# A change to a kernel

A Trainium2 kernel in raw Bass. Each change is traced through the code before it is run; then its result is given, and at the end why.

## The inputs

From the reference program:

~~~python
kernel_name = 'mk_conv_preact_d1_conv_nchw256_f8da57'
_drawn_inputs = setup_inputs
def setup_inputs(seed: int = 0):
    np.random.seed(seed)
    _w = jnp.asarray
    def _rec_inputs():
        import jax
        import jax.numpy as jnp
        _gk = jax.random.key(seed)
        x = 7.22e-05 + 1 * jax.random.normal(jax.random.fold_in(_gk, 1), (8, 256, 64, 64), jnp.float32)
        return x
    x = _rec_inputs()
    def _L0_conv_setup():
        import jax, jax.numpy as jnp
        import numpy as np
        H = 8
        DK = 64
        L = 64
        BN_EPS = 1e-05
        def calc_reindexing_tensor(l, Lr):
            x = jnp.arange(l)[:, None, None]
            i = jnp.arange(l)[None, :, None]
            r = jnp.arange(-(Lr - 1), Lr)[None, None, :]
            return ((i - x == r) & (jnp.abs(i - x) <= Lr)).astype(jnp.float32)
        key = jax.random.key(seed)
        ks = jax.random.split(key, 6)
        b, c, x, y = (8, 256, 64, 64)
        dim_hidden = H * DK
        return {'img': jax.random.normal(ks[0], (b, c, x, y), jnp.float32), 'w_qkv': jax.random.normal(ks[1], (dim_hidden * 3, c), jnp.float32) * 0.02, 'w_out': jax.random.normal(ks[2], (c, dim_hidden), jnp.float32) * 0.02, 'b_out': jnp.zeros((c,), jnp.float32), 'rel_rows': jax.random.normal(ks[3], (2 * L - 1, DK), jnp.float32), 'rel_columns': jax.random.normal(ks[4], (2 * L - 1, DK), jnp.float32), 'bn_gamma': jnp.ones((DK,), jnp.float32), 'bn_beta': jnp.zeros((DK,), jnp.float32)}
    _L0_conv_all = _L0_conv_setup()
    _L0_conv_in = {k: v for k, v in _L0_conv_all.items() if k in ('w_qkv', 'w_out', 'b_out', 'rel_rows', 'rel_columns', 'bn_gamma', 'bn_beta', )}
    del _L0_conv_all
    return {
        "x": x,
        "L0_conv_w_qkv": _L0_conv_in["w_qkv"],
        "L0_conv_w_out": _L0_conv_in["w_out"],
        "L0_conv_b_out": _L0_conv_in["b_out"],
        "L0_conv_rel_rows": _L0_conv_in["rel_rows"],
        "L0_conv_rel_columns": _L0_conv_in["rel_columns"],
        "L0_conv_bn_gamma": _L0_conv_in["bn_gamma"],
        "L0_conv_bn_beta": _L0_conv_in["bn_beta"],
    }
def setup_inputs(seed=0):
    import zlib
    import numpy as np
    out = dict(_drawn_inputs(seed))
    spreads = {'L0_conv_b_out': (0.0, 0.8), 'L0_conv_bn_gamma': (1.0, 0.2), 'L0_conv_bn_beta': (0.0, 0.1)}
    factors = {}
    for name, (base, spread) in spreads.items():
        noise = np.random.default_rng([zlib.crc32(name.encode()), seed]).standard_normal(out[name].shape)
        drawn = base * np.exp(spread * noise) if base else spread * noise
        out[name] = jnp.asarray(drawn.astype(out[name].dtype))
    for name, factor in factors.items():
        out[name] = (out[name] * factor).astype(out[name].dtype)
    return out
~~~

## The kernel

This version passes the check below. Parts that the changes do not touch are left out, as marked.

~~~python
from contextlib import ExitStack
import concourse.bass as bass
from concourse import mybir
F32 = mybir.dt.float32
F16 = mybir.dt.float16
ALU = mybir.AluOpType
ACT = mybir.ActivationFunctionType
AX = mybir.AxisListType
P = 128
GN_EPS = 1e-5
BN_EPS = 1e-5
TINY = 1e-30
BANKS = 5
BANK = 512
YST = 2
YB = 4
XB = 2
def attention_kernel(nc, x, w_qkv_t, w_out_t, b_out, rel_rows_t, rel_cols_t, gamma, beta,
                     ident_in, group_in, parity_in, out):
    NB, C, H, W = x.shape
    CC = C // P
    DK = rel_rows_t.shape[0]
    HID = w_out_t.shape[0]
    HP = HID // P
    PIX = H * W
    HALF = W // 2
    NT = NB * HP
    NREL = 2 * W - 1
# ... lines 29 to 31 left out
    q_dram = nc.dram_tensor("q_scratch", (NT, 2, DK, 2, 2, H * HALF), F16, kind="Internal").ap()
    y_dram = nc.dram_tensor("y_scratch", (NT, 2, HALF, 2, DK, H), F32, kind="Internal").ap()
    c_dram = nc.dram_tensor("ctx_scratch", (NT, P, DK), F32, kind="Internal").ap()
    TERMS = ((0, 0), (0, 1), (1, 0))
    KV, Q, SX, YH = 16, 8, 8, 8
    def turn_of(first=False, final=False):
        order = [("kv", 0, i) for i in range(KV)] if first else []
        for hp in range(HP):
# ... lines 40 to 53 left out
    NF = len(loop_turn)
    SHIFT = len(first_turn) - NF
    assert NF % BANKS == 0
    def at(b, key):
        if isinstance(b, int) and b == 0:
            return first_turn.index(key)
        kind, hp, i = key
        order = final_turn if isinstance(b, int) and b == NB - 1 else loop_turn
# ... lines 62 to 64 left out
    with ExitStack() as top:
        def sb(name, shape, dt, c=top):
            return c.enter_context(nc.sbuf_tensor(name, list(shape), dt))
        def ps(name, shape, c=top):
            return c.enter_context(nc.psum_tensor(name, list(shape), F32))
        def sem(name, c=top):
            return c.enter_context(nc.semaphore(name))
        bank = ps("bank", [P, BANKS, BANK])
        ctx_ps = ps("ctx_ps", [P, BANK])
        small_ps = ps("small_ps", [P, BANK])
        gn_ps = ps("gn_ps", [P, BANK])
        scale_all = sb("scale_all", [P, 4], F32)
        inv_all = sb("inv_all", [P, 4], F32)
        factors = sb("factors", [P, 4], F32)
        rc_both = sb("rc_both", [P, P], F16)
        rc_rest = sb("rc_rest", [P, P], F16)
        ones = sb("ones", [P, P], F32)
# ... lines 82 to 94 left out
        with ExitStack() as st, nc.Block() as block:
# ... lines 96 to 107 left out
            def _(sp):
                sp.dma_start(w_f[:, :, :], w_qkv_t.rearrange("(a p) n -> p a n", p=P)).then_inc(s_ld, 16)
                sp.dma_start(wo_f[:, :, :], w_out_t.rearrange("(a p) n -> p a n", p=P)).then_inc(s_ld, 16)
                sp.dma_start(ident[:, :], ident_in[:, :]).then_inc(s_ld, 16)
                sp.dma_start(group[:, :], group_in[:, :]).then_inc(s_ld, 16)
                sp.dma_start(parity[:, :], parity_in[:, :]).then_inc(s_ld, 16)
                for g in range(2):
                    sp.dma_start(rel_in[g * 64:g * 64 + 64, 0, :], rel_rows_t[:, :]).then_inc(s_ld, 16)
                    sp.dma_start(rel_in[g * 64:g * 64 + 64, 1, :], rel_cols_t[:, :]).then_inc(s_ld, 16)
                for c in range(CC):
                    sp.dma_start(x_f[:, c, :], x_chunks[0, c]).then_inc(x_in, 16)
                sp.wait_ge(s_ld, 144)
            @block.gpsimd
            def _(pool):
                pool.wait_ge(s_mx, 4)
                pool.partition_all_reduce(scale_all[:, :], mx[:, :], P, bass.bass_isa.ReduceOp.max).then_inc(s_all, 1)
                pool.memset(minus_half[:, :], -0.5).then_inc(s_all, 1)
            @block.vector
            def _(dve):
                dve.memset(rr_f[:, :], 0.0).then_inc(s_zero, 1)
                dve.memset(rc_rest[:, :], 0.0).then_inc(s_zero, 1)
                dve.memset(ones[:, :], 1.0)
                dve.memset(acc[:, :], 0.0)
                dve.wait_ge(s_ld, 144)
                dve.tensor_tensor(fold[:, :], ident[:, 0:DK], ident[:, DK:P], ALU.add)
                dve.wait_ge(s_zero, 2)
                for g in range(2):
                    s = slice(g * 64, g * 64 + 64)
                    dve.tensor_copy(rr_f[s, g:2 * NREL:2], rel_in[s, 0, :]).then_inc(s_zero, 1)
                dve.wait_ge(s_zero, 4)
                for n, t in enumerate((w_f[:, :, :], rr_f[:, :], rel_in[:, 1, :], wo_f[:, :, :])):
                    axis = AX.XY if n in (0, 3) else AX.X
                    dve.tensor_reduce(mx[:, n:n + 1], t, axis, ALU.max,
                                      apply_absolute_value=True).then_inc(s_mx, 1)
                dve.wait_ge(s_all, 1)
                dve.tensor_scalar(scale_all[:, :], scale_all[:, :], TINY, None, ALU.max).then_inc(s_sc, 1)
                dve.wait_ge(s_sc, 1)
                dve.reciprocal(inv_all[:, :], scale_all[:, :]).then_inc(s_sc, 1)
                dve.tensor_tensor(factors[:, 1:2], scale_all[:, 0:1], scale_all[:, 0:1], ALU.mult).then_inc(s_sc, 1)
                dve.tensor_tensor(factors[:, 2:3], scale_all[:, 0:1], scale_all[:, 2:3], ALU.mult).then_inc(s_sc, 1)
                dve.wait_ge(s_sc, 4)
                dve.tensor_tensor(factors[:, 0:1], scale_all[:, 0:1], inv_all[:, 2:3], ALU.mult).then_inc(s_sc, 1)
                dve.tensor_tensor(factors[:, 1:2], factors[:, 1:2], scale_all[:, 1:2], ALU.mult).then_inc(s_sc, 1)
                dve.tensor_tensor(factors[:, 2:3], factors[:, 2:3], scale_all[:, 3:4], ALU.mult).then_inc(s_sc, 1)
                for k, (src, hi, lo) in enumerate(((w_f[:, :, :], w_hi[:, :, :], w_lo[:, :, :]),
                                                   (rr_f[:, :], rr_hi[:, :], rr_lo[:, :]))):
                    dve.wait_ge(s_hi, k + 1)
                    dve.scalar_tensor_tensor(lo, src, inv_all[:, k:k + 1], hi,
                                             ALU.mult, ALU.subtract).then_inc(s_sc, 1)
                dve.wait_ge(s_hi, 3)
                dve.scalar_tensor_tensor(rc_rest[0:64, 0:NREL], rel_in[0:64, 1, :], inv_all[0:64, 2:3],
                                         rc_both[0:64, 0:NREL], ALU.mult, ALU.subtract).then_inc(s_sc, 1)
                dve.wait_ge(s_sc, 10)
            @block.scalar
            def _(act):
                act.wait_ge(s_sc, 2)
                for k, (src, hi) in enumerate(((w_f[:, :, :], w_hi[:, :, :]), (rr_f[:, :], rr_hi[:, :]),
                                               (rel_in[:, 1, :], rc_both[:, 0:NREL]))):
                    act.activation(hi, src, ACT.Copy, scale=inv_all[:, k:k + 1]).then_inc(s_hi, 1)
        with p1, nc.Block() as block:
# ... lines 168 to 172 left out
            VW = P + 2
# ... lines 174 to 196 left out
            filled = sem("filled", p1)
            hi_done = sem("hi_done", p1)
            freed = sem("freed", p1)
# ... lines 200 to 222 left out
            init = sem("init", p1)
            NXC = 4
            XC = PIX // NXC
            NBN = 16 + 1 + 2 + 2 + 1 + 4 + 2
            def evacuated(b, key):
                return at(b, key) + (BANKS + 1)
# ... lines 229 to 233 left out
            def turns(eng, turn):
                turn(0, first_turn)
                with eng.Fori(1, NB - 1) as b:
                    turn(b, loop_turn)
                turn(NB - 1, final_turn)
# ... lines 239 to 258 left out
                def turn(b, order):
                    if order is not final_turn:
                        sp.wait_ge(x_lo_done, (b + 1) * (CC * NXC))
                        load_x(b + 1)
                    for hp in range(HP):
                        before = order is not first_turn or hp > 0
                        if before:
                            for i in range(4):
                                store_y(b, hp - 1, i)
                            store_context(b * HP + (hp - 1))
                            for i in range(4, YH - 1):
                                store_y(b, hp - 1, i)
                        sp.wait_ge(freed, evacuated(b, ("q", hp, Q - 1)))
                        for part, src in enumerate((q_hi, q_lo)):
                            for g in range(2):
                                sp.dma_start(q_dram[b * HP + hp].rearrange("l d h g n -> l g d h n")[part, g],
                                             src[g * 64:g * 64 + 64, :, :, :, :].rearrange("p h a y x -> p h (a y x)")
                                             ).then_inc(q_st, 16)
                        if before:
                            store_y(b, hp - 1, YH - 1)
                    if order is final_turn:
                        for i in range(YH):
                            store_y(b, HP - 1, i)
                        store_context(b * HP + (HP - 1))
# ... lines 283 to 289 left out
            def _(pe):
# ... lines 291 to 314 left out
                def turn(b, order):
                    for n, (kind, hp, i) in enumerate(order):
                        N = at(b, (kind, hp, i))
# ... lines 318 to 378 left out
                def split_x(nth, piece):
                    act.wait_ge(x_norm, nth * 8 + piece * CC + 1)
                    s = slice(piece * XC, piece * XC + XC)
                    act.activation(x_hi[:, 0, s], x_f[:, 0, s], ACT.Copy).then_inc(x_hi_a, 1)
# ... lines 383 to 443 left out
            def _(dve):
# ... lines 445 to 515 left out
                def turn(b, order):
                    for n, (kind, hp, i) in enumerate(order):
# ... lines 518 to 568 left out
                        for h, j in chain(order, n):
                            th = b * HP + h
                            if j == 2:
                                dve.wait_ge(small, th * 2 + 1)
                                dve.tensor_reduce(colmax[:, :], small_ps[:, 0:P], AX.X, ALU.max,
                                                  negate=True).then_inc(max_done, 1)
                                dve.wait_ge(max_done, th * 3 + 1)
                                dve.tensor_scalar(diag[:, :], ident[:, :], colmax[:, 0:1], None,
                                                  ALU.mult).then_inc(max_done, 1)
                            if j == 5:
                                dve.wait_ge(small, th * 2 + 2)
                                dve.wait_ge(shifted_b, th * 2)
                                dve.tensor_copy(negmax[:, :], small_ps[:, P:2 * P]).then_inc(max_done, 1)
                            if 6 <= j < 8:
                                if j == 6:
# ... lines 584 to 598 left out
            @block.gpsimd
            def _(pool):
                def split_x(nth, j):
                    pool.wait_ge(x_hi_b, nth * NXC + (j + 1))
                    s = slice(j * XC, j * XC + XC)
                    pool.tensor_tensor(x_lo[:, 1, s], x_f[:, 1, s], x_hi[:, 1, s], ALU.subtract).then_inc(x_lo_done, 1)
                def gn_power(nth):
                    pool.wait_ge(bn_done, nth * NBN + 26)
                    pool.tensor_tensor(rstd[:, :], rstd[:, :], minus_half[:, 0:CC], ALU.pow).then_inc(gn_root, 1)
                gn_power(0)
                for j in range(NXC):
                    split_x(0, j)
                def shift(t, j):
                    if j == 2:
                        pool.wait_ge(max_done, t * 3 + 3)
                    kk = k_f[:, 8 * j:8 * j + 8, :]
                    pool.tensor_tensor(kk, kk, negmax[:, :].unsqueeze(1).to_broadcast([P, 8, P]),
                                       ALU.add).then_inc(shifted_b, 1)
                def split_p(t, j):
                    pool.wait_ge(p_hi_done, t * 4 + (j + 1))
                    s = slice(8 * j, 8 * j + 8)
                    pool.tensor_tensor(p_lo[:, s, :], k_f[:, s, :], p_hi[:, s, :],
                                       ALU.subtract).then_inc((p_lo_a, p_lo_b)[j // 2], 1)
                def turn(b, order):
                    for n, (kind, hp, i) in enumerate(order):
                        if (kind, hp, i) == ("yh", 1, YH - 1) and order is not final_turn:
                            gn_power(b + 1)
                        for h, j in chain(order, n):
                            if 6 <= j < 8:
                                shift(b * HP + h, j - 4)
                            if 11 <= j < 15:
                                split_p(b * HP + h, j - 11)
                        if kind == "yh" and hp == HP - 2 and i % 2 == 1 and order is not final_turn:
                            split_x(b + 1, i // 2)
                turns(pool, turn)
        SY, RO, PR = 8, 8, CC * 8
        SY_BEFORE = (0, 0, 0, 0, 1, 3, 5, 8)
        def turn2_of(first=False, final=False):
            order = [("sy", 0, i) for i in range(SY)] if first else []
            for hp in range(HP):
                done = 0
                for i in range(RO):
                    if hp == 0 and not first and i < RO // 2:
                        order += [("pr", -1, CC * (i + RO // 2) + m) for m in range(CC)]
                    if hp == HP - 1 and not final and i >= RO // 2:
                        order += [("pr", 0, CC * (i - RO // 2) + m) for m in range(CC)]
                    if not (final and hp == HP - 1):
                        order += [("sy", hp + 1, j) for j in range(done, SY_BEFORE[i])]
                        done = SY_BEFORE[i]
                    order.append(("ro", hp, i))
                    if final and hp == HP - 1 and i >= 2:
                        order += [("pr", 0, CC * (i - 2) + m) for m in range(CC)]
            return order + ([("pr", 0, u) for u in range(PR - 2 * CC, PR)] if final else [])
        first_turn2, loop_turn2, final_turn2 = turn2_of(first=True), turn2_of(), turn2_of(final=True)
        NF2 = len(loop_turn2)
        SHIFT2 = len(first_turn2) - NF2
        assert NF2 % BANKS == 0
        def at2(b, key):
            if isinstance(b, int) and b == 0:
                return first_turn2.index(key)
            kind, hp, i = key
            order = final_turn2 if isinstance(b, int) and b == NB - 1 else loop_turn2
            if kind == "sy" and hp == 0:
                return b * NF2 + (SHIFT2 + loop_turn2.index((kind, HP, i)) - NF2)
            return b * NF2 + (SHIFT2 + order.index(key))
        def evacuated2(b, key):
            return at2(b, key) + (BANKS + 1)
        def bank_of2(order, n):
            return (n if order is first_turn2 else n + SHIFT2) % BANKS
        def turns2(eng, turn):
            turn(0, first_turn2)
            with eng.Fori(1, NB - 1) as b:
                turn(b, loop_turn2)
            turn(NB - 1, final_turn2)
        YC = 4
        XY = H // YC
        XA = XY // YB
        XS = 4
        DVE_NORM = (2, 3)
        with ExitStack() as p2, nc.Block() as block:
            q2 = sb("q2", [P, 2, 2, 2, H // XB, HALF, XB], F16, p2)
            y_f = sb("y_f", [P, 2, DK, H], F32, p2)
            yb_hi = sb("yb_hi", [P, H // YB, 2, DK, YB], F16, p2)
            yb_lo = sb("yb_lo", [P, H // YB, 2, DK, YB], F16, p2)
            sy_hi = sb("sy_hi", [P, 2, H, W], F16, p2)
            sy_lo = sb("sy_lo", [P, 2, H, W], F16, p2)
            o_hi = sb("o_hi", [P, HP, PIX], F16, p2)
            o_lo = sb("o_lo", [P, HP, PIX], F16, p2)
            wo_hi = sb("wo_hi", [P, HP, C], F16, p2)
            wo_lo = sb("wo_lo", [P, HP, C], F16, p2)
            c_f = sb("c_f", [P, 2, DK], F32, p2)
            cb_both = sb("cb_both", [P, 2, 2, DK], F16, p2)
            cb_rest = sb("cb_rest", [P, 2, 2, DK], F16, p2)
# ... lines 692 to 698 left out
            filled = sem("filled2", p2)
            hi_done = sem("hi_done2", p2)
            freed = sem("freed2", p2)
            const_in = sem("const_in", p2)
            stat = sem("stat", p2)
# ... lines 704 to 712 left out
            yb_hi_done = sem("yb_hi_done", p2)
            yb_lo_done = sem("yb_lo_done", p2)
# ... lines 715 to 719 left out
            def _(sp):
                def load_q(b, hp, c):
                    x0 = c * XY
                    for part in range(2):
                        rows = slice(part * 64, part * 64 + 64)
                        sp.dma_start(q2[rows, hp % 2, :, :, x0 // XB:(x0 + XY) // XB, :, :].rearrange("p h g a y x -> p (h g) (a y x)"),
                                     q_dram[b * HP + hp].rearrange("l d h g n -> l d (h g) n")
                                     [part, :, :, x0 * HALF:(x0 + XY) * HALF]).then_inc(q_in[hp % 2], 16)
                def load_y(b, hp):
                    for h in range(2):
# ... lines 730 to 732 left out
                def load_context(b, hp):
                    for part in range(2):
                        sp.dma_start(c_f[part * 64:part * 64 + 64, :, :],
                                     c_dram[b * HP + hp].rearrange("(h d) e -> d h e", h=2)).then_inc(c_in, 16)
                def load_residual(b, image, u):
                    m, nn = u % CC, u // CC
                    sp.wait_ge(out_st[u % XS], b * (PR // XS * 16) + (image * (PR // XS) + u // XS + 1) * 16)
                    sp.dma_start(x_res[:, u % XS, :], x_chunks[b + image, m][:, nn * BANK:(nn + 1) * BANK]
                                 ).then_inc(x_in[u % XS], 16)
                for s in range(XS):
                    sp.sem_inc(out_st[s], 16)
# ... lines 744 to 751 left out
                load_context(0, 1)
                sp.wait_ge(yb_lo_done, YC)
                load_y(0, 2)
                def turn(b, order):
                    for hp in range(HP):
                        more = order is not final_turn2 or hp + 2 < HP
                        for i in range(RO):
                            if hp == HP - 1 and i in (4, 5) and order is not final_turn2:
                                for m in range(CC):
                                    load_residual(b, 0, XS + CC * (i - 4) + m)
                            if hp == 0 and i < 2 and order is not first_turn2:
                                for m in range(CC):
                                    load_residual(b, -1, PR - XS + CC * i + m)
                            if i % 2 == 1 and more:
                                c = i // 2
                                sp.wait_ge(filled, at2(b, ("ro", hp, i)) + 1)
                                load_q(b, hp + 2, c)
                            if i == RO - 1 and (order is not final_turn2 or hp + 3 < HP):
                                sp.wait_ge(yb_lo_done, (b * HP + (hp + 2)) * YC)
                                load_y(b, hp + 3)
                            if i == 1 and more:
                                sp.wait_ge(cb_lo_done, b * HP + (hp + 2))
                                load_context(b, hp + 2)
                            if hp == HP - 2 and i == 5:
                                if order is first_turn2:
                                    sp.wait_ge(stat, 11)
                                    sp.wait_ge(w_split, 3)
                                for u in range(XS):
                                    load_residual(b, 0, u)
                            if hp == HP - 1 and i == RO - 1 and order is not final_turn2:
                                for u in range(2 * XS, PR - XS):
                                    load_residual(b, 0, u)
                    if order is final_turn2:
                        for u in range(XS, PR):
                            load_residual(b, 0, u)
                turns2(sp, turn)
                for s in range(XS):
                    sp.wait_ge(out_st[s], 16 * (NB * PR // XS + 1))
            @block.tensor
            def _(pe):
                pe.wait_ge(init, 5)
                pe.wait_ge(stat, 1)
                pe.matmul(small_ps[:, 0:2 * DK], ones[:, :], st[:, :, :].rearrange("p s e -> p (s e)"),
                          start=True, stop=True).then_inc(stat_ps, 1)
                def turn(b, order):
                    for n, (kind, hp, i) in enumerate(order):
                        t = b * HP + hp
                        r = bank_of2(order, n)
                        pe.wait_ge(freed, at2(b, (kind, hp, i)) + 1)
                        if kind == "sy":
                            if i == 0:
                                pe.wait_ge(q_in[hp % 2], (b * 2 + (hp // 2 + 1)) * (32 * YC))
                            for j in range(8):
                                y = 8 * i + j
                                for k, table in enumerate((rc_both, rc_rest)):
                                    for h in range(2):
                                        mm = pe.matmul(bank[h * 64:h * 64 + 64, r, j * 64:j * 64 + 64],
                                                       table[:, W - 1 - y:W - 1 - y + 64],
                                                       q2[:, hp % 2, h, y // HALF, :, y % HALF, :],
                                                       start=k == 0, stop=k == 1)
                        elif kind == "ro":
                            if i == 0:
                                pe.wait_ge(cb_lo_done, t + 1)
                                pe.wait_ge(freed, evacuated2(b, ("sy", hp, SY - 1)))
                            if i % 2 == 0:
                                pe.wait_ge(yb_lo_done, t * YC + (i // 2 + 1))
                            both = bank[:, r, :].rearrange("p (a x g y) -> p g a x y", x=XB, g=2, y=HALF)
                            for g in range(2):
                                for k, context in enumerate((cb_both, cb_rest)):
                                    for h in range(2):
                                        pe.matmul(both[h * 64:h * 64 + 64, g], context[:, hp % 2, h, :],
                                                  q2[:, hp % 2, h, g, 4 * i:4 * i + 4, :, :].rearrange("p a y x -> p a x y"),
                                                  start=(g == 0 and k == 0), stop=False, skip_group_check=True)
                            for j in range(8):
                                xx = 8 * i + j
                                for k, (a, m) in enumerate(TERMS):
                                    mm = pe.matmul(bank[:, r, j * 64:j * 64 + 64],
                                                   (yb_hi, yb_lo)[a][:, xx // YB, :, :, xx % YB].rearrange("p h e -> p (h e)"),
                                                   (sy_hi, sy_lo)[m][:, hp % 2, xx, :],
                                                   start=False, stop=(j == 7 and k == 2), skip_group_check=True)
                        else:
                            m, nn = i % CC, i // CC
                            if order is first_turn2 and i == 0:
                                pe.wait_ge(w_split, 3)
                            if hp == 0 and m == 0:
                                pe.wait_ge(freed, evacuated2(b, ("ro", HP - 1, nn)))
                            if hp == -1 and m == 0:
                                pe.wait_ge(freed, b * NF2 + (SHIFT2 + loop_turn2.index(("ro", HP - 1, nn)) - NF2 + BANKS + 1))
                            for h in range(HP):
                                for k, (a, mo) in enumerate(TERMS):
                                    mm = pe.matmul(bank[:, r, :], (wo_hi, wo_lo)[a][:, h, m * P:m * P + P],
                                                   (o_hi, o_lo)[mo][:, h, nn * BANK:(nn + 1) * BANK],
                                                   start=(h == 0 and k == 0), stop=(h == HP - 1 and k == 2))
                        mm.then_inc(filled, 1)
                turns2(pe, turn)
            @block.scalar
            def _(act):
                def split_context(t, hp):
                    act.wait_ge(c_in, t * 32 + 32)
                    act.activation(cb_both[:, hp % 2, :, :], c_f[:, :, :], ACT.Copy).then_inc(cb_hi_done, 1)
                def split_piece(t, hp, c):
                    if isinstance(t, int) and t == 0 and c in DVE_NORM:
                        act.wait_ge(y_norm_b, 2 * (c - DVE_NORM[0]) + 2)
                    else:
                        act.wait_ge(y_norm, t * (2 * YC) + (2 * c + 2))
                    for h in range(2):
                        own = slice(h * 64, h * 64 + 64)
                        o = act.activation(yb_hi[own, c * XA:(c + 1) * XA, h, :, :],
                                           y_f[own, hp % 2, :, c * XY:(c + 1) * XY].rearrange("p e (a x) -> p a e x", x=YB),
                                           ACT.Copy)
                    o.then_inc(yb_hi_done, 1)
                def store(b, image, u):
                    m, nn = u % CC, u // CC
                    act.wait_ge(freed, evacuated2(b, ("pr", image, u)))
                    act.dma_start(out_chunks[b + image, m][:, nn * BANK:(nn + 1) * BANK],
                                  x_res[:, u % XS, :]).then_inc(out_st[u % XS], 16)
                act.dma_start(gam[:, :], gamma.unsqueeze(0).to_broadcast([P, DK])).then_inc(const_in, 16)
                act.dma_start(bet[:, :], beta.unsqueeze(0).to_broadcast([P, DK])).then_inc(const_in, 16)
                act.dma_start(bias[:, :], b_out.rearrange("(c p) -> p c", p=P),
                              allow_slow_non_contiguous=True).then_inc(const_in, 16)
                act.dma_start(wo_f[:, :, :], w_out_t.rearrange("(a p) n -> p a n", p=P)).then_inc(const_in, 16)
                act.wait_ge(const_in, 64)
                split_context(0, 0)
                LATER = 3
                def turn(b, order):
                    for n, (kind, hp, i) in enumerate(order):
                        t = b * HP + hp
                        src = bank[:, bank_of2(order, n), :]
                        if kind == "pr":
                            act.wait_ge(x_in[i % XS], b * (PR // XS * 16) + (hp * (PR // XS) + i // XS + 1) * 16)
                            act.activation(x_res[:, i % XS, :], x_res[:, i % XS, :], ACT.Identity,
                                           bias=bias[:, i % CC:i % CC + 1]).then_inc(hi_done, 1)
                        else:
                            act.wait_ge(filled, at2(b, (kind, hp, i)) + 1)
                        if kind == "sy":
                            act.activation(sy_hi[:, hp % 2, :, 8 * i:8 * i + 8],
                                           src.rearrange("p (y x) -> p x y", y=8), ACT.Copy).then_inc(hi_done, 1)
                            if hp == 0 and i % 2 == 1:
                                split_piece(0, 0, i // 2)
                        elif kind == "ro":
                            act.activation(o_hi[:, hp, i * BANK:(i + 1) * BANK], src, ACT.Copy).then_inc(hi_done, 1)
                            if order is not final_turn2 or hp + 1 < HP:
                                if i == 0:
                                    split_context(t + 1, hp + 1)
                                if i % 2 == 1:
                                    split_piece(t + 1, hp + 1, i // 2)
                        if n >= LATER and order[n - LATER][0] == "pr":
                            store(b, order[n - LATER][1], order[n - LATER][2])
                    if order is final_turn2:
                        for u in range(PR - LATER, PR):
                            store(b, 0, u)
                turns2(act, turn)
            @block.vector
            def _(dve):
                dve.memset(cb_rest[64:128, :, :, :], 0.0).then_inc(init, 1)
                dve.sem_inc(freed, BANKS)
                for k in range(2):
                    o = dve.tensor_scalar(st[:, k, :], fold[:, :], acc[:, k:k + 1], None, ALU.mult)
                o.then_inc(stat, 1)
                dve.wait_ge(const_in, 64)
                dve.wait_ge(stat_ps, 1)
                dve.tensor_scalar(mean[:, :], small_ps[:, 0:DK], 0.5 / NB, None, ALU.mult).then_inc(stat, 1)
                dve.tensor_scalar(var[:, :], small_ps[:, DK:2 * DK], 0.5 / NB, None, ALU.mult).then_inc(stat, 1)
                dve.wait_ge(stat, 3)
                dve.tensor_tensor(y_mul[:, :], mean[:, :], mean[:, :], ALU.mult).then_inc(stat, 1)
                dve.wait_ge(stat, 4)
                dve.tensor_tensor(var[:, :], var[:, :], y_mul[:, :], ALU.subtract).then_inc(stat, 1)
                dve.wait_ge(stat, 5)
                dve.tensor_scalar(var[:, :], var[:, :], factors[:, 1:2], factors[:, 1:2],
                                  ALU.mult, ALU.mult).then_inc(stat, 1)
                dve.wait_ge(stat, 6)
                dve.tensor_scalar(var[:, :], var[:, :], 0.0, BN_EPS, ALU.max, ALU.add).then_inc(stat, 1)
                dve.wait_ge(root, 1)
                dve.tensor_tensor(y_mul[:, :], var[:, :], gam[:, :], ALU.mult).then_inc(stat, 1)
                dve.wait_ge(stat, 8)
                dve.tensor_scalar(y_mul[:, :], y_mul[:, :], factors[:, 1:2], None, ALU.mult).then_inc(stat, 1)
                dve.wait_ge(stat, 9)
                dve.tensor_tensor(mean[:, :], mean[:, :], y_mul[:, :], ALU.mult).then_inc(stat, 1)
                dve.wait_ge(stat, 10)
                dve.tensor_tensor(y_add[:, :], bet[:, :], mean[:, :], ALU.subtract).then_inc(stat, 1)
                def split_context(t, hp):
                    dve.wait_ge(cb_hi_done, t + 1)
                    dve.tensor_tensor(cb_rest[0:64, hp % 2, :, :], c_f[0:64, :, :], cb_both[0:64, hp % 2, :, :],
                                      ALU.subtract).then_inc(cb_lo_done, 1)
                def normalise_first(c):
                    yy = y_f[:, 0, :, c * XY:(c + 1) * XY]
                    dve.wait_ge(stat, 11)
                    dve.wait_ge(y_in[0], 32)
                    dve.tensor_tensor(yy, yy, y_mul[:, :].unsqueeze(2).to_broadcast([P, DK, XY]),
                                      ALU.mult).then_inc(y_norm_b, 1)
                    dve.wait_ge(y_norm_b, 2 * (c - DVE_NORM[0]) + 1)
                    dve.tensor_tensor(yy, yy, y_add[:, :].unsqueeze(2).to_broadcast([P, DK, XY]),
                                      ALU.add).then_inc(y_norm_b, 1)
                def split_piece(t, hp, c):
                    dve.wait_ge(yb_hi_done, t * YC + (c + 1))
                    for h in range(2):
                        own, s = slice(h * 64, h * 64 + 64), slice(c * XA, (c + 1) * XA)
                        o = dve.tensor_tensor(yb_lo[own, s, h, :, :],
                                              y_f[own, hp % 2, :, c * XY:(c + 1) * XY].rearrange("p e (a x) -> p a e x", x=YB),
                                              yb_hi[own, s, h, :, :], ALU.subtract)
                    o.then_inc(yb_lo_done, 1)
                split_context(0, 0)
                def turn(b, order):
                    for n, (kind, hp, i) in enumerate(order):
                        t = b * HP + hp
                        dve.wait_ge(hi_done, at2(b, (kind, hp, i)) + 1)
                        src = bank[:, bank_of2(order, n), :]
                        if kind == "sy":
                            s = slice(8 * i, 8 * i + 8)
                            dve.tensor_tensor(sy_lo[:, hp % 2, :, s], src.rearrange("p (y x) -> p x y", y=8),
                                              sy_hi[:, hp % 2, :, s], ALU.subtract).then_inc(freed, 1)
                            if hp == 0 and i in (3, 5):
                                normalise_first((i + 1) // 2)
                            if hp == 0 and i % 2 == 1:
                                split_piece(0, 0, i // 2)
                        elif kind == "ro":
                            s = slice(i * BANK, (i + 1) * BANK)
                            dve.tensor_tensor(o_lo[:, hp, s], src, o_hi[:, hp, s], ALU.subtract).then_inc(freed, 1)
                            if order is not final_turn2 or hp + 1 < HP:
                                if i == 0:
                                    split_context(t + 1, hp + 1)
                                if i % 2 == 1:
                                    split_piece(t + 1, hp + 1, i // 2)
                            if order is first_turn2 and hp == 0 and i == RO - 1:
                                dve.tensor_scalar(wo_f[:, :, :], wo_f[:, :, :], inv_all[:, 3:4], None,
                                                  ALU.mult).then_inc(w_split, 1)
                                dve.wait_ge(w_split, 1)
                                dve.tensor_copy(wo_hi[:, :, :], wo_f[:, :, :]).then_inc(w_split, 1)
                                dve.wait_ge(w_split, 2)
                                dve.tensor_tensor(wo_lo[:, :, :], wo_f[:, :, :], wo_hi[:, :, :],
                                                  ALU.subtract).then_inc(w_split, 1)
                        else:
                            dve.wait_ge(filled, at2(b, (kind, hp, i)) + 1)
                            dve.scalar_tensor_tensor(x_res[:, i % XS, :], src, factors[:, 2:3],
                                                     x_res[:, i % XS, :], ALU.mult, ALU.add).then_inc(freed, 1)
                turns2(dve, turn)
            @block.gpsimd
            def _(pool):
                for tile in (yb_hi, yb_lo):
                    pool.memset(tile[0:64, :, 1, :, :], 0.0).then_inc(init, 1)
                    pool.memset(tile[64:128, :, 0, :, :], 0.0).then_inc(init, 1)
                pool.wait_ge(stat, 7)
                pool.tensor_tensor(var[:, :], var[:, :], minus_half[:, :], ALU.pow).then_inc(root, 1)
                pool.wait_ge(stat, 11)
                def normalise(b, hp, pieces):
                    t = b * HP + hp
                    pool.wait_ge(y_in[hp % 2], (b * 2 + (hp // 2 + 1)) * 32)
                    for c in pieces:
                        yy = y_f[:, hp % 2, :, c * XY:(c + 1) * XY]
                        pool.tensor_tensor(yy, yy, y_mul[:, :].unsqueeze(2).to_broadcast([P, DK, XY]),
                                           ALU.mult).then_inc(y_norm, 1)
                        pool.wait_ge(y_norm, t * (2 * YC) + (2 * c + 1))
                        pool.tensor_tensor(yy, yy, y_add[:, :].unsqueeze(2).to_broadcast([P, DK, XY]),
                                           ALU.add).then_inc(y_norm, 1)
                normalise(0, 0, range(DVE_NORM[0]))
                pool.wait_ge(y_norm, 2 * DVE_NORM[0])
                pool.sem_inc(y_norm, 2 * len(DVE_NORM))
                for hp in range(1, HP):
                    normalise(0, hp, range(YC))
                with pool.Fori(1, NB) as b:
                    for hp in range(HP):
                        normalise(b, hp, range(YC))
def kernel(x, L0_conv_w_qkv, L0_conv_w_out, L0_conv_b_out, L0_conv_rel_rows, L0_conv_rel_columns,
# ... lines 1015 to 1032 left out
    args = [nc.dram_tensor(n, a.shape, mybir.dt.from_np(a.dtype), kind="ExternalInput").ap()
            for n, a in arrays.items()]
    out = nc.dram_tensor("out", arrays["x"].shape, F32, kind="ExternalOutput").ap()
# ... lines 1036 to 1039 left out
~~~

## The check

Each version is built for the chip and then run in the instruction-level simulator with its race detector on. The run must end, and the outputs must be finite and agree with the reference within bounds. A version can fail by a data race, a semaphore race, a deadlock, NaN or inf, wrong values, a read of memory that it has not written, or a refusal by the build. The simulator fills memory that was never written with NaN and refuses most reads of bytes that still belong to an earlier tile.

## Change 1, to the kernel above

~~~diff
--- before.py
+++ after.py
@@ -11,6 +11,7 @@
 BN_EPS = 1e-5
 TINY = 1e-30
 BANKS = 5
+BANKS2 = 8
 BANK = 512
 YST = 2
 YB = 4
@@ -69,10 +70,9 @@
             return c.enter_context(nc.psum_tensor(name, list(shape), F32))
         def sem(name, c=top):
             return c.enter_context(nc.semaphore(name))
-        bank = ps("bank", [P, BANKS, BANK])
-        ctx_ps = ps("ctx_ps", [P, BANK])
-        small_ps = ps("small_ps", [P, BANK])
-        gn_ps = ps("gn_ps", [P, BANK])
+        bank = ps("bank", [P, BANKS2, BANK])
+        CTX, SMALL, GN = BANKS, BANKS + 1, BANKS + 2
+        ctx_ps, small_ps, gn_ps = (bank[:, k, :] for k in (CTX, SMALL, GN))
         scale_all = sb("scale_all", [P, 4], F32)
         inv_all = sb("inv_all", [P, 4], F32)
         factors = sb("factors", [P, 4], F32)
@@ -632,27 +632,27 @@
                             split_x(b + 1, i // 2)
                 turns(pool, turn)
         SY, RO, PR = 8, 8, CC * 8
-        SY_BEFORE = (0, 0, 0, 0, 1, 3, 5, 8)
+        SY_BEFORE = (0, 2, 5, 8)
         def turn2_of(first=False, final=False):
             order = [("sy", 0, i) for i in range(SY)] if first else []
             for hp in range(HP):
                 done = 0
-                for i in range(RO):
+                for i in range(0, RO, 2):
                     if hp == 0 and not first and i < RO // 2:
-                        order += [("pr", -1, CC * (i + RO // 2) + m) for m in range(CC)]
+                        order += [("pr", -1, CC * (i + RO // 2) + u) for u in range(2 * CC)]
                     if hp == HP - 1 and not final and i >= RO // 2:
-                        order += [("pr", 0, CC * (i - RO // 2) + m) for m in range(CC)]
+                        order += [("pr", 0, CC * (i - RO // 2) + u) for u in range(2 * CC)]
                     if not (final and hp == HP - 1):
-                        order += [("sy", hp + 1, j) for j in range(done, SY_BEFORE[i])]
-                        done = SY_BEFORE[i]
-                    order.append(("ro", hp, i))
+                        order += [("sy", hp + 1, j) for j in range(done, SY_BEFORE[i // 2])]
+                        done = SY_BEFORE[i // 2]
+                    order += [("ro", hp, i), ("ro", hp, i + 1)]
                     if final and hp == HP - 1 and i >= 2:
-                        order += [("pr", 0, CC * (i - 2) + m) for m in range(CC)]
+                        order += [("pr", 0, CC * (i - 2) + u) for u in range(2 * CC)]
             return order + ([("pr", 0, u) for u in range(PR - 2 * CC, PR)] if final else [])
         first_turn2, loop_turn2, final_turn2 = turn2_of(first=True), turn2_of(), turn2_of(final=True)
         NF2 = len(loop_turn2)
         SHIFT2 = len(first_turn2) - NF2
-        assert NF2 % BANKS == 0
+        assert NF2 % BANKS2 == 0
         def at2(b, key):
             if isinstance(b, int) and b == 0:
                 return first_turn2.index(key)
@@ -662,9 +662,9 @@
                 return b * NF2 + (SHIFT2 + loop_turn2.index((kind, HP, i)) - NF2)
             return b * NF2 + (SHIFT2 + order.index(key))
         def evacuated2(b, key):
-            return at2(b, key) + (BANKS + 1)
+            return at2(b, key) + (BANKS2 + 1)
         def bank_of2(order, n):
-            return (n if order is first_turn2 else n + SHIFT2) % BANKS
+            return (n if order is first_turn2 else n + SHIFT2) % BANKS2
         def turns2(eng, turn):
             turn(0, first_turn2)
             with eng.Fori(1, NB - 1) as b:
@@ -673,13 +673,13 @@
         YC = 4
         XY = H // YC
         XA = XY // YB
-        XS = 4
+        XS = 8
         DVE_NORM = (2, 3)
         with ExitStack() as p2, nc.Block() as block:
             q2 = sb("q2", [P, 2, 2, 2, H // XB, HALF, XB], F16, p2)
             y_f = sb("y_f", [P, 2, DK, H], F32, p2)
-            yb_hi = sb("yb_hi", [P, H // YB, 2, DK, YB], F16, p2)
-            yb_lo = sb("yb_lo", [P, H // YB, 2, DK, YB], F16, p2)
+            yb_hi = sb("yb_hi", [P, H // YB, DK, YB], F16, p2)
+            yb_lo = sb("yb_lo", [P, H // YB, DK, YB], F16, p2)
             sy_hi = sb("sy_hi", [P, 2, H, W], F16, p2)
             sy_lo = sb("sy_lo", [P, 2, H, W], F16, p2)
             o_hi = sb("o_hi", [P, HP, PIX], F16, p2)
@@ -756,12 +756,9 @@
                     for hp in range(HP):
                         more = order is not final_turn2 or hp + 2 < HP
                         for i in range(RO):
-                            if hp == HP - 1 and i in (4, 5) and order is not final_turn2:
-                                for m in range(CC):
-                                    load_residual(b, 0, XS + CC * (i - 4) + m)
                             if hp == 0 and i < 2 and order is not first_turn2:
                                 for m in range(CC):
-                                    load_residual(b, -1, PR - XS + CC * i + m)
+                                    load_residual(b, -1, PR - 4 + CC * i + m)
                             if i % 2 == 1 and more:
                                 c = i // 2
                                 sp.wait_ge(filled, at2(b, ("ro", hp, i)) + 1)
@@ -779,7 +776,7 @@
                                 for u in range(XS):
                                     load_residual(b, 0, u)
                             if hp == HP - 1 and i == RO - 1 and order is not final_turn2:
-                                for u in range(2 * XS, PR - XS):
+                                for u in range(XS, PR - 4):
                                     load_residual(b, 0, u)
                     if order is final_turn2:
                         for u in range(XS, PR):
@@ -789,7 +786,7 @@
                     sp.wait_ge(out_st[s], 16 * (NB * PR // XS + 1))
             @block.tensor
             def _(pe):
-                pe.wait_ge(init, 5)
+                pe.wait_ge(init, 1)
                 pe.wait_ge(stat, 1)
                 pe.matmul(small_ps[:, 0:2 * DK], ones[:, :], st[:, :, :].rearrange("p s e -> p (s e)"),
                           start=True, stop=True).then_inc(stat_ps, 1)
@@ -798,6 +795,8 @@
                         t = b * HP + hp
                         r = bank_of2(order, n)
                         pe.wait_ge(freed, at2(b, (kind, hp, i)) + 1)
+                        if order is first_turn2 and r == SMALL and n < BANKS2:
+                            pe.wait_ge(stat, 3)
                         if kind == "sy":
                             if i == 0:
                                 pe.wait_ge(q_in[hp % 2], (b * 2 + (hp // 2 + 1)) * (32 * YC))
@@ -813,22 +812,37 @@
                             if i == 0:
                                 pe.wait_ge(cb_lo_done, t + 1)
                                 pe.wait_ge(freed, evacuated2(b, ("sy", hp, SY - 1)))
-                            if i % 2 == 0:
-                                pe.wait_ge(yb_lo_done, t * YC + (i // 2 + 1))
-                            both = bank[:, r, :].rearrange("p (a x g y) -> p g a x y", x=XB, g=2, y=HALF)
-                            for g in range(2):
-                                for k, context in enumerate((cb_both, cb_rest)):
-                                    for h in range(2):
-                                        pe.matmul(both[h * 64:h * 64 + 64, g], context[:, hp % 2, h, :],
-                                                  q2[:, hp % 2, h, g, 4 * i:4 * i + 4, :, :].rearrange("p a y x -> p a x y"),
-                                                  start=(g == 0 and k == 0), stop=False, skip_group_check=True)
-                            for j in range(8):
-                                xx = 8 * i + j
-                                for k, (a, m) in enumerate(TERMS):
-                                    mm = pe.matmul(bank[:, r, j * 64:j * 64 + 64],
-                                                   (yb_hi, yb_lo)[a][:, xx // YB, :, :, xx % YB].rearrange("p h e -> p (h e)"),
-                                                   (sy_hi, sy_lo)[m][:, hp % 2, xx, :],
-                                                   start=False, stop=(j == 7 and k == 2), skip_group_check=True)
+                            if i % 2 == 1:
+                                continue
+                            pe.wait_ge(yb_lo_done, t * YC + (i // 2 + 1))
+                            pe.wait_ge(freed, at2(b, (kind, hp, i)) + 2)
+                            banks = (r, (r + 1) % BANKS2)
+                            def content(k, context):
+                                for j in range(2):
+                                    both = bank[:, banks[j], :].rearrange("p (a x g y) -> p g a x y", x=XB, g=2, y=HALF)
+                                    for g in range(2):
+                                        for h in range(2):
+                                            pe.matmul(both[h * 64:h * 64 + 64, g], context[:, hp % 2, h, :],
+                                                      q2[:, hp % 2, h, g, 4 * (i + j):4 * (i + j) + 4, :, :]
+                                                      .rearrange("p a y x -> p a x y"),
+                                                      start=(g == 0 and k == 0), stop=False, skip_group_check=True)
+                            def relative(swap):
+                                for j in range(8):
+                                    for k, (a, m) in enumerate(TERMS):
+                                        for h in (swap, 1 - swap):
+                                            own = slice(h * 64, h * 64 + 64)
+                                            xx = 8 * (i + (h ^ swap)) + j
+                                            mm = pe.matmul(bank[own, banks[h ^ swap], j * 64:j * 64 + 64],
+                                                           (yb_hi, yb_lo)[a][own, xx // YB, :, xx % YB],
+                                                           (sy_hi, sy_lo)[m][own, hp % 2, xx, :], start=False,
+                                                           stop=(swap == 1 and j == 7 and k == 2), skip_group_check=True)
+                                            if swap == 1 and j == 7 and k == 2:
+                                                mm.then_inc(filled, 1)
+                            content(0, cb_both)
+                            relative(0)
+                            content(1, cb_rest)
+                            relative(1)
+                            continue
                         else:
                             m, nn = i % CC, i // CC
                             if order is first_turn2 and i == 0:
@@ -836,7 +850,7 @@
                             if hp == 0 and m == 0:
                                 pe.wait_ge(freed, evacuated2(b, ("ro", HP - 1, nn)))
                             if hp == -1 and m == 0:
-                                pe.wait_ge(freed, b * NF2 + (SHIFT2 + loop_turn2.index(("ro", HP - 1, nn)) - NF2 + BANKS + 1))
+                                pe.wait_ge(freed, b * NF2 + (SHIFT2 + loop_turn2.index(("ro", HP - 1, nn)) - NF2 + BANKS2 + 1))
                             for h in range(HP):
                                 for k, (a, mo) in enumerate(TERMS):
                                     mm = pe.matmul(bank[:, r, :], (wo_hi, wo_lo)[a][:, h, m * P:m * P + P],
@@ -854,12 +868,9 @@
                         act.wait_ge(y_norm_b, 2 * (c - DVE_NORM[0]) + 2)
                     else:
                         act.wait_ge(y_norm, t * (2 * YC) + (2 * c + 2))
-                    for h in range(2):
-                        own = slice(h * 64, h * 64 + 64)
-                        o = act.activation(yb_hi[own, c * XA:(c + 1) * XA, h, :, :],
-                                           y_f[own, hp % 2, :, c * XY:(c + 1) * XY].rearrange("p e (a x) -> p a e x", x=YB),
-                                           ACT.Copy)
-                    o.then_inc(yb_hi_done, 1)
+                    act.activation(yb_hi[:, c * XA:(c + 1) * XA, :, :],
+                                   y_f[:, hp % 2, :, c * XY:(c + 1) * XY].rearrange("p e (a x) -> p a e x", x=YB),
+                                   ACT.Copy).then_inc(yb_hi_done, 1)
                 def store(b, image, u):
                     m, nn = u % CC, u // CC
                     act.wait_ge(freed, evacuated2(b, ("pr", image, u)))
@@ -904,7 +915,7 @@
             @block.vector
             def _(dve):
                 dve.memset(cb_rest[64:128, :, :, :], 0.0).then_inc(init, 1)
-                dve.sem_inc(freed, BANKS)
+                dve.sem_inc(freed, BANKS2)
                 for k in range(2):
                     o = dve.tensor_scalar(st[:, k, :], fold[:, :], acc[:, k:k + 1], None, ALU.mult)
                 o.then_inc(stat, 1)
@@ -944,12 +955,10 @@
                                       ALU.add).then_inc(y_norm_b, 1)
                 def split_piece(t, hp, c):
                     dve.wait_ge(yb_hi_done, t * YC + (c + 1))
-                    for h in range(2):
-                        own, s = slice(h * 64, h * 64 + 64), slice(c * XA, (c + 1) * XA)
-                        o = dve.tensor_tensor(yb_lo[own, s, h, :, :],
-                                              y_f[own, hp % 2, :, c * XY:(c + 1) * XY].rearrange("p e (a x) -> p a e x", x=YB),
-                                              yb_hi[own, s, h, :, :], ALU.subtract)
-                    o.then_inc(yb_lo_done, 1)
+                    s = slice(c * XA, (c + 1) * XA)
+                    dve.tensor_tensor(yb_lo[:, s, :, :],
+                                      y_f[:, hp % 2, :, c * XY:(c + 1) * XY].rearrange("p e (a x) -> p a e x", x=YB),
+                                      yb_hi[:, s, :, :], ALU.subtract).then_inc(yb_lo_done, 1)
                 split_context(0, 0)
                 def turn(b, order):
                     for n, (kind, hp, i) in enumerate(order):
@@ -987,9 +996,6 @@
                 turns2(dve, turn)
             @block.gpsimd
             def _(pool):
-                for tile in (yb_hi, yb_lo):
-                    pool.memset(tile[0:64, :, 1, :, :], 0.0).then_inc(init, 1)
-                    pool.memset(tile[64:128, :, 0, :, :], 0.0).then_inc(init, 1)
                 pool.wait_ge(stat, 7)
                 pool.tensor_tensor(var[:, :], var[:, :], minus_half[:, :], ALU.pow).then_inc(root, 1)
                 pool.wait_ge(stat, 11)
~~~

### Trace

1. Hunks in order:
   - `BANKS2 = 8`.
   - `bank` grows to 8 PSUM banks. `ctx_ps`, `small_ps` and `gn_ps` become views of banks 5, 6 and 7.
   - `turn2_of` emits `ro` in adjacent pairs, with new `SY_BEFORE` and `pr` groups of four.
   - `evacuated2`, `bank_of2`, the `hp == -1` wait and the initial `freed` credit move to 8.
   - `XS` 4→8 (`x_res` slots, `x_in`, `out_st`), and the residual load sites move.
   - `yb_hi`/`yb_lo` lose the `h` axis. Their zero memsets go, and `init` 5→1.
   - PE waits `stat` 3 before its first `sy` in bank 6.
   - The `ro` matmuls become `content`/`relative` on two banks.
   - ACT and DVE `split_piece` each become one instruction.

2. Schedule by hand (HP=4, CC=2, PR=16).
   - First turn: 8 `sy`, then per hp 8 `ro` and 8 `sy`, plus `pr` 0..7 at hp 3, so 8+64+8 = 80.
   - Loop: 64 + 8 + 8 = 80. `pr(-1,8..11)` comes at i=0, `pr(-1,12..15)` at i=2, `pr(0,0..3)` at i=4, `pr(0,4..7)` at i=6.
   - Final: 8 + 24 + 32 + 16 = 80, where `pr` 0..3 follow `ro(3,3)` and 12..15 come last.
   - NF2 % 8 = 0 and SHIFT2 = 0. `ro(3,·)` has the same position in the first and loop lists, so the `hp == -1` formula also holds for b=1.

3. Bank credits. `freed` starts at 8. Position n waits for n+1, which means evacuations through n-8. A pair also waits `at2(...) + 2`, clearing n-7, the former owner of bank r+1. `evacuated2` = at+9 is 8 plus at+1 evacuations. At `ro(0,0)`, n=8, the wait on `sy(0,7)` asks for 16, which earlier fills supply. For hp>0, `sy(hp,7)` sits at n-3, again earlier. No wait points forward.

4. Does `filled` keep order, one per position? Odd i hits `continue` with no increment. Even i increments twice in `relative(1)`: first h=1, with `banks[h ^ swap]` = banks[0], then h=0 on banks[1]. Bank r's final write therefore carries increment n and bank r+1's carries n+1. The Trainium skill's TensorE page says matmuls start and complete in program order, so earlier writes to bank r have landed when ACT reads it, while the last matmul touches only r+1.

5. Coverage of the sums. Swap 0 writes bank r on partitions 0–63 (xx=8i+j) and bank r+1 on 64–127 (xx=8(i+1)+j); swap 1 writes the other halves. Each half gets three TERMS for each j. `content(0)` starts each half-bank at g=0; g=1 finds clear bits on disjoint columns and overwrites, as the skill's PSUM page describes. Every column is written before any `relative` adds. `content(1)` adds with `start` false. All contributions of the old 128-row block-diagonal product remain, minus the zeros.

6. Do the 64-row tiles collide in PSUM? The PSUM page warns against two row tiles writing one bank at once. Adjacent `relative` matmuls use row tile 0 and row tile 64, but always on different banks and also different halves. Between the swaps lies `content(1)`, whose 128-row operands occupy both row tiles. Operands at partitions 0 or 64 match output partitions 0 or 64, which is a legal tile position.

7. One oddity: `stop` is set only in swap 1, so bank r partitions 0–63 never see a stop. Earlier only columns 448–511 saw one. These matmuls carry `skip_group_check=True`, and `stop` does not alter hardware data. The next `sy` there begins with a start. What a builder would make of this is not shown, so no fault is drawn from it.

8. Bank 6 at the phase head. The statistics matmul writes `small_ps`, and DVE reads it into `mean` and `var`, raising `stat` to 2 and 3. The first `sy` at n=6 has r=6 and waits `stat` 3. DVE reaches 3 needing only `const_in` and `stat_ps`, both independent of the `sy` stream. Banks 5 and 7 were last used in the earlier Block. The views are two-dimensional, so `small_ps[:, 0:P]` still slices; total PSUM is 8 × 2 KiB.

9. The yb buffers: who reads the removed zeros? The `relative` reads take `own` rows only, and `split_piece` fills all 128 partitions from `y_f`. For overwriting, piece c holds xx 16c..16c+15, exactly one pair. ACT rewrites it at odd i after `filled` for position n+1, when the whole pair has completed. DVE's `yb_lo` write follows through `hi_done` and `yb_hi_done`. The remaining `init` increment is the `cb_rest` memset, so waiting for 1 is reachable and still covers it.

10. q2, sy and context. `load_q` for hp+2 piece c follows `filled` for odd i; PE read a = 8c..8c+7, the same x range. `sy(hp+1)` now starts before `ro(hp,2)` and needs q loaded after `ro(hp-1,7)`, which is earlier. `sy_hi[(hp+1)%2]` was last read by `ro(hp-1)`, complete before ACT's `filled` wait passes. `cb_both` is rewritten only at `ro(hp,0)`, after `ro(hp-1)`.

11. Residual slots with XS=8.
    - At hp 2, i=5, u 0..7 wait `out_st` ≥ 32b+16; for b≥1 that needs stores of the previous image's 8..15, issued during hp 0 of the same turn.
    - At hp 3, i=7, u 8..11 wait 32b+32: stores of u 0..3, three items after their `pr`.
    - In the next turn, with b advanced, u 12..15 wait 32b: stores of u 4..7 of the earlier image.
    - `pr(-1,12)` comes after `ro(0,1)`, while SP loads 14 and 15 before waiting on that `ro`.
    - In the final turn 8..15 load after the slots' stores; `pr` 15 needs store 7, issued while handling `pr` 8.
    - The last wait is 16·17 and matches preset plus 16 stores per slot. Each u is loaded once.

12. o buffers: `pr(-1)` for nn 4,5 precedes the new `ro(0,4)`, and nn 6,7 precedes `ro(0,6)`. ACT's `filled` wait on those `ro` positions orders the overwrite.

13. Space: the two yb buffers shrink 8 KiB each, while `x_res` would grow 8 KiB. The declarations of `x_res`, `x_in` and `out_st` are left out; whether they scale with `XS`, and what the `stat`/`w_split` waits protect, cannot be read here.

14. Weighing: no printed line gives a fault. The riskiest new access is PE writing bank r+1 inside a pair; `pe.wait_ge(freed, at2(b, (kind, hp, i)) + 2)` closes it, with the reversed order in `relative(1)` closing the read side. Residual doubt lies in the unseen `x_res` placement and the missing stops. The forecast is a pass.

Verdict before the run: it passes the check (chance of passing: 85 in 100).

### Result

The version passed the check. It also gave the right result on a Trainium2 chip.

## Why change 1 passed

A near version failed with a data race:

~~~text
PsumBankConflict: PSUM bank conflict (core 0): Activation READ(bank) and the earlier PE WRITE(bank) both use PSUM bank 0, partitions 64-95, and nothing orders them: the earlier instruction is PE instruction #25017 and engine Activation is only synchronized with PE instructions through #25016.
Prior Instruction I-16881 :  PE Matmult out=[dt.float32@bank_set+262592:[[4096, 64], [1, 64]]] in=[dt.float16@sy_hi_set+524736:[[8192, 64], [1, 64]], dt.float16@yb_lo_set+262403:[[4096, 64], [4, 64]]] start_tensor_calc=False stop_tensor_calc=True tile_size=(64, 64) tile_position=(64, 64)  update:S[filled2]++1
[cut]
~~~

From that version to this one:

~~~diff
--- before.py
+++ after.py
@@ -830,5 +830,5 @@
                                 for j in range(8):
                                     for k, (a, m) in enumerate(TERMS):
-                                        for h in range(2):
+                                        for h in (swap, 1 - swap):
                                             own = slice(h * 64, h * 64 + 64)
                                             xx = 8 * (i + (h ^ swap)) + j
~~~

The tightest place is the end of `relative(1)`. There two matmuls carry `mm.then_inc(filled, 1)`, and ACT reads bank r after the first of those increments (`act.wait_ge(filled, at2(b, (kind, hp, i)) + 1)`).

With `for h in (swap, 1 - swap)`, swap 1 runs h=1 first. `banks[h ^ swap]` is then `banks[0]`, so bank r is finished by the matmul that raises the first increment. The last matmul, h=0, writes only partitions 0–63 of the next bank. The TensorE page states that matmuls complete in program order, so the first increment covers every earlier write to bank r.

In the near version `range(2)` ran h=0 first. The first increment came from `banks[1]`, and the last matmul, h=1, still wrote bank r on partitions 64–127. The message shows this: an Activation read and a PE write both use bank 0, partitions 64-95. The write has `tile_position=(64, 64)`, reads `yb_lo` and `sy_hi` (the third of `TERMS`) and updates `filled2`. Activation is synchronized only through #25016, one matmul before #25017.

The deciding rule, that engines sharing a bank and quadrant must be ordered, comes from the PSUM page and the message.

The trace in hindsight. The forecast was right. Step 4 decided it: it followed which bank each of the two increments closes, and that is exactly the point where the near version broke. Step 14 names the same reversed order as what closes the read side.



Step 7 lists one half without a stop; partitions 64–127 of bank r+1 also never see one. The pass settles that doubt for the build and the simulator, and the run on the chip gave the right result. Step 13 rested on left-out declarations of `x_res`, `x_in` and `out_st`; the pass shows that they work with `XS = 8`.

To carry over. When one group of matmuls fills two PSUM banks and signals each with its own increment, check that the matmul carrying a bank's increment is the last one to write that bank, in the loop order actually issued.
